# A change to a kernel

A Trainium2 kernel in raw Bass. Each change is traced through the code before it is run; then its result is given, and at the end why.

## The inputs

From the reference program:

~~~python
kernel_name = 'mk_gnn_resnorm_d2_gnn_r8_8b49ae'
~~~

The reference program's inputs, by name, type and shape:

~~~text
x: float32 [12500, 64]
src: int32 [400000]
dst: int32 [400000]
edge_attr_32: float32 [400000, 32]
L0_gnn_W1n: float32 [64, 128]
L0_gnn_b1n: float32 [128]
L0_gnn_W2n: float32 [128, 64]
L0_gnn_b2n: float32 [64]
L0_gnn_W1e: float32 [32, 64]
L0_gnn_b1e: float32 [64]
L0_gnn_W2e: float32 [64, 64]
L0_gnn_b2e: float32 [64]
L0_gnn_res_w: float32 [1]
L0_gnn_dp_scale: float32 [1]
L0_gnn_gamma: float32 [64]
L0_gnn_beta: float32 [64]
L1_gnn_W: float32 [64, 64]
L1_gnn_b: float32 [64]
~~~

## The kernel

This version passes the check below. Parts that the changes do not touch are left out, as marked.

~~~python
import concourse.bass as bass
from concourse import mybir
from contextlib import ExitStack
def gnn_two_layers(nc, x, src, dst, edge_attr, W1n, b1n, W2n, b2n, W1e, b1e, W2e, b2e,
                   res_w, dp_scale, gamma, beta, W, b, out):
    f32, i32, bf16 = mybir.dt.float32, mybir.dt.int32, mybir.dt.bfloat16
    ALU, ACT, AX = mybir.AluOpType, mybir.ActivationFunctionType, mybir.AxisListType
    P = 128
    N, D = x.shape
    E, DE = edge_attr.shape
    HN = W1n.shape[1]
    EPS = 1e-5
    SLOPE = 0.1
    K = 25
    GE = K * P
    G = E // GE
    assert G * GE == E and HN == P and D == 64 and DE == 32
    B = -(-N // P)
    NL = N - (B - 1) * P
    R = D + 2
    Q = 4
    S = -(-K // Q)
    W_OF = [min(Q, K - Q * s) for s in range(S)]
    BIAS = 2 * S
# ... lines 25 to 31 stand in the diff
            return ctx.enter_context(nc.sbuf_tensor(name, shape, dt))
        def sem(name):
            return ctx.enter_context(nc.semaphore(name))
# ... lines 35 to 65 stand in the diff
        upper_f = sb("upper_f", [P, P])
        counts_T = sb("counts_T", [P, P])
        ones_b = sb("ones_b", [P, P], bf16)
        zeros_b = sb("zeros_b", [1, 512], bf16)
        assert (Q + 1) * B <= 512
        ones_f = sb("ones_f", [1, P])
        w1n = sb("w1n", [P, 2, P])
        w2n = sb("w2n", [P, D])
        b1n_c = sb("b1n_c", [P, 1])
        b2n_r = sb("b2n_r", [1, D])
# ... lines 76 to 82 stand in the diff
        gam = sb("gam", [P, D])
        bet = sb("bet", [P, D])
        scl = sb("scl", [P, 2])
        scale = sb("scale", [P, 1])
        mean = sb("mean", [P, BP])
# ... lines 88 to 102 stand in the diff
        s_wzero = sem("weight_tiles_zeroed")
        s_load = sem("weights_loaded")
# ... lines 105 to 108 left out
        s_rngd = sem("ranges_made")
        s_rngst = sem("ranges_stored")
        s_rngld = [sem("dst_ranges_loaded"), sem("src_ranges_loaded")]
# ... lines 112 to 120 left out
        s_ea = [sem(f"edge_features_in{q}") for q in range(2)]
        s_idx = [sem(f"src_indices_in{q}") for q in range(2)]
        s_ix6 = sem("dst_indices_copied")
        s_tp = sem("edge_transposed")
        s_tc = sem("edge_transpose_copied")
        s_l1 = sem("edge_layer1_done")
# ... lines 127 to 132 stand in the diff
        s_hist = sem("buckets_counted")
        s_total = sem("bucket_totals_ready")
# ... lines 135 to 142 stand in the diff
        s_m4 = [sem(f"node_marks{i}") for i in range(S)]
        s_u4 = [sem(f"node_marks_used{i}") for i in range(S)]
# ... lines 145 to 147 left out
        s_ob4 = sem("buckets_marked_again")
        s_pa = sem("ranks_ready")
        s_pl = sem("places_of_blocks_added")
        s_run = sem("next_places_advanced")
        s_pm = sem("ranks_picked")
        s_pr = sem("positions_summed")
        s_pi = sem("positions_rounded")
# ... lines 155 to 157 left out
        s_free5 = sem("stage5_group_summed")
        s_g2 = sem("hop_rows_made")
        s_g2st = sem("hop_rows_stored")
        s_rows6 = [sem(f"hop_rows_gathered{q}") for q in range(2)]
        s_free6 = sem("stage6_group_summed")
# ... lines 163 to 166 left out
        s_hT = sem("h2_transposed")
        s_hTs = sem("h2_transpose_copied")
        s_lin = sem("last_product_done")
        s_res = sem("residual_added")
        s_fin = sem("output_made")
        s_out = sem("output_stored")
# ... lines 173 to 179 stand in the diff
        def step(g, s):
            return g * S + s
        def through(n):
# ... lines 183 to 188 stand in the diff
            for i in range(apart):
                body(i, 2 * i, 0)
# ... lines 191 to 196 left out
        def over_groups(e, body, apart=0):
            over(e, G, body, apart)
# ... lines 199 to 246 stand in the diff
        @block.sync
        def _(e):
            e.dma_start(dst_g[0:G, :], dst.rearrange("(g e) -> g e", e=GE)).then_inc(s_dg, 16)
# ... lines 250 to 252 left out
            e.dma_start(X[0:NL, B - 1, :], x[(B - 1) * P:N, :]).then_inc(s_xld, 16)
            for i_sb, i_dr in ((src_i, src), (dst_i, dst)):
# ... lines 255 to 265 stand in the diff
                slot = ea[:, q, 0:4, :].rearrange("p k f -> p (k f)").rearrange("p (b f) -> p b f", b=2)
                if isinstance(j, int) and j == NP - 1:
# ... lines 268 to 311 left out
        def _(e):
            e.memset(ident[:, :], 0.0).then_inc(s_fill, 1)
            e.memset(upper_f[:, :], 1.0).then_inc(s_fill, 1)
            e.memset(ones_b[:, :], 1.0).then_inc(s_fill, 1)
            e.memset(zeros_b[:, :], 0.0)
            e.memset(ones_f[:, :], 1.0)
            for q in range(2):
# ... lines 319 to 325 stand in the diff
            e.iota(thr[:, 1:2], [[0, 1]], base=GE - 1, channel_multiplier=GE, **lanes)
            e.wait_ge(s_fill, 3)
            e.affine_select(out=ident[:, :], in_=ident[:, :], compare_op=ALU.not_equal, fill=1.0,
                            base=0, pattern=[[-1, P]], channel_multiplier=1)
            e.affine_select(out=upper[:, :], in_=ones_b[:, :], compare_op=ALU.is_gt, fill=0.0,
                            base=0, pattern=[[1, P]], channel_multiplier=-1)
# ... lines 332 to 366 left out
        @block.scalar
        def _(e):
# ... lines 369 to 375 stand in the diff
                     (gam[:, :], row_of(gamma, P)), (bet[:, :], row_of(beta, P)),
                     (scl[:, 0:1], row_of(dp_scale, P)), (scl[:, 1:2], row_of(res_w, P))]
# ... lines 378 to 380 left out
            for to, of in loads:
                e.dma_start(to, of).then_inc(s_load, 16)
# ... lines 383 to 385 left out
            def node_copies(i, j, q):
                e.wait_ge(s_xT, pair_through(j))
                e.wait_ge(s_n1, pair_through(j - 2))
                nc.scalar.activation(eaT[:, q, :], bank[0][:, q * P:(q + 1) * P],
                                     ACT.Copy).then_inc(s_xTs, 1)
                e.wait_ge(s_n1, pair_through(j))
                e.wait_ge(s_nl, pair_through(j - 2))
                nc.scalar.activation(hb[:, q, :], bank[1 + q][:, 0:2 * P], ACT.Identity,
                                     bias=b1n_c[:, :]).then_inc(s_nb, 1)
# ... lines 395 to 416 stand in the diff
                nc.scalar.activation(std[:, :], var[:, :], ACT.Sqrt).then_inc(s_dev, 1)
            for n in range(3):
                deviation(n)
            e.sem_inc(s_rec, 1)
            def rows_out(i, g, q):
                if not isinstance(i, int) or i > 0:
                    e.wait_ge(s_sc[q], i * (16 * K))
# ... lines 424 to 444 left out
            def h2_copies(i, j, q):
                e.wait_ge(s_hT, pair_through(j))
                e.wait_ge(s_lin, pair_through(j - 2))
                nc.scalar.activation(eaT[:, q, :], bank[0][:, q * P:(q + 1) * P],
                                     ACT.Copy).then_inc(s_hTs, 1)
            over(e, NP, h2_copies)
# ... lines 451 to 465 stand in the diff
            e.wait_ge(s_load, 16 * N_LOADS)
            def node_network(i, j, q):
                e.wait_ge(s_xr[q], (i + 1) * 16 if not (isinstance(j, int) and j == NP - 1) else (i + 2) * 16)
# ... lines 469 to 480 left out
                for h in range(2):
                    o = bank[3 + q][:, h * D:(h + 1) * D]
                    nc.tensor.matmul(o, ones_f[:, :], b2n_r[:, :], start=True, stop=False)
                    mm = nc.tensor.matmul(o, hl[:, q, h * P:(h + 1) * P], w2n[:, :], start=False, stop=True)
# ... lines 485 to 549 stand in the diff
                e.wait_ge(s_rec, g + 1)
                for c in range(4):
                    nc.tensor.matmul(bank[c][:, :], ones_b[0:1, :], zeros_b[:, :], start=True, stop=False)
# ... lines 553 to 558 stand in the diff
                            mm = nc.tensor.matmul(bank[k // 8][:, (k % 8) * D:(k % 8 + 1) * D], OH[:, k, :],
                                                  U[:, bass.ds(blk, 1), :].rearrange("p a f -> p (a f)"),
                                                  start=False, stop=False)
                        mm.then_inc(s_u4[s], 1)
                    e.reg_add(seen4, seen4, 1)
                for c in range(4):
                    mm = nc.tensor.matmul(bank[c][:, :], ones_b[0:1, :], zeros_b[:, :], start=False, stop=True)
                mm.then_inc(s_sel, 1)
                for s in range(S):
# ... lines 568 to 592 stand in the diff
            e.wait_ge(s_wTs, 1)
            def last_product(i, j, q):
                e.wait_ge(s_h2, pair_through(j))
                e.wait_ge(s_hTs, pair_through(j - 2))
                nc.tensor.transpose(bank[0][:, q * P:(q + 1) * P],
                                    hb[:, q, 0:P], ident[:, :]).then_inc(s_hT, 1)
# ... lines 599 to 605 left out
                mm.then_inc(s_lin, 1)
            over(e, NP, last_product)
        @block.vector
        def _(e):
            done = [0]
            def link(ins):
# ... lines 612 to 622 stand in the diff
                e.sem_inc(v.added, 1)
# ... lines 624 to 628 left out
            nc.vector.memset(ea[:, :, :, :], 0.0).then_inc(s_wzero, 1)
            e.wait_ge(s_dg, 16)
# ... lines 631 to 638 stand in the diff
                e.wait_ge(s_n2, pair_through(j - 2))
                nc.vector.scalar_tensor_tensor(out=hl[:, q, :], in0=hb[:, q, :], scalar=SLOPE,
                                               in1=hb[:, q, :], op0=ALU.mult, op1=ALU.max).then_inc(s_nl, 1)
                e.wait_ge(s_n2, pair_through(j))
                nc.vector.tensor_copy(U[:, bass.ds(j * 2, 2), :],
# ... lines 644 to 684 stand in the diff
            def norm(t, to, squares, n):
# ... lines 686 to 706 left out
            link(nc.vector.tensor_tensor(U[:, :, :], U[:, :, :], bet[:, :].unsqueeze(1).to_broadcast(wide), ALU.add))
# ... lines 708 to 725 stand in the diff
                by_tile = dst_row[:, q, :].rearrange("p (e k) -> p k e", k=K)
# ... lines 727 to 732 stand in the diff
                                                node_id[:, bass.ds(blk, 1)], None,
                                                ALU.is_equal).then_inc(s_m4[s], 1)
                    e.reg_add(seen4, seen4, 1)
# ... lines 736 to 763 stand in the diff
            over_groups(e, marks_and_places)
            e.wait_ge(s_rngld[1], 16)
            def keep_and_mark(i, g, q):
                e.wait_ge(s_m[q], (i + 1) * 16)
                nc.vector.tensor_copy(src_cols(g).unsqueeze(2), msg[:, q, :, D:D + 1].bitcast(i32))
# ... lines 769 to 787 stand in the diff
                h2 = hb[:, q, 0:P].rearrange("p (b f) -> p b f", f=D)
                e.wait_ge(s_hT, pair_through(j - 2))
                nc.vector.tensor_tensor(h2, H[:, pair, :], U[:, pair, :], ALU.add).then_inc(s_ha, 1)
                e.wait_ge(s_ha, j + 1)
                nc.vector.tensor_tensor(h2, h2, dinv[:, pair].unsqueeze(2).to_broadcast([P, 2, D]),
                                        ALU.mult).then_inc(s_h2, 1)
# ... lines 794 to 818 left out
~~~

## The check

Each version is built for the chip and then run in the instruction-level simulator with its race detector on. The run must end, and the outputs must be finite and agree with the reference within bounds. A version can fail by a data race, a semaphore race, a deadlock, NaN or inf, wrong values, a read of memory that it has not written, or a refusal by the build. The simulator fills memory that was never written with NaN and refuses most reads of bytes that still belong to an earlier tile. The race detector takes semaphore waits and drains, with what follows from them, as order. Queue order serves between TensorE's matmuls and transposes, except in the row-tile case below; on another engine it does not order a compute instruction's write after an earlier compute instruction's read, whatever the distance. It also counts as data races, when nothing orders them, two engines on one PSUM bank and 32-partition quadrant, reads included; two matmuls from different row tiles of one tiling mode into one bank and quadrant; and two Pool instructions in which different Q7 cores both read or both write the same 16 partitions, the cores being counted from each operand's start partition. A wait on an engine's compute instruction covers its earlier compute instructions. Most reads of SBUF or PSUM bytes last written under another tensor's name are refused, padding included.

## Change 1, to the kernel above

~~~diff
--- before.py
+++ after.py
@@ -25,7 +25,7 @@
     BP = B
     NP = B // 2
     assert B % 2 == 0 and NP % 2 == 1
-    assert B * Q <= 512
+    assert B * Q <= 512 and S == 7 and G % 2 == 1 and B < 128
     ctx = ExitStack()
     with ctx:
         def sb(name, shape, dt=f32):
@@ -35,31 +35,32 @@
         node_rows = nc.dram_tensor("node_rows", [BP * P, D], f32).ap()
         hop_rows = nc.dram_tensor("hop_rows", [BP * P, D], f32).ap()
         sorted_rows = nc.dram_tensor("sorted_rows", [E, R], f32).ap()
-        range_dram = nc.dram_tensor("range_dram", [4, P], i32).ap()
+        range_dram = nc.dram_tensor("range_dram", [2, P], i32).ap()
         X = sb("X", [P, BP, D])
-        TAB_W = max(B * (D + 1), 2 * GE)
+        TAB_W = max((B + 1) * (D + 1), 2 * GE)
         tab = sb("tab", [P, TAB_W])
         agg0 = tab[:, 0:B * (D + 1)].rearrange("p (b f) -> p b f", f=D + 1)
         dst_row = tab[:, 0:2 * GE].bitcast(i32).rearrange("p (q e) -> p q e", q=2)
         U = sb("U", [P, BP, D])
-        H = sb("H", [P, BP, D])
+        H_all = sb("H", [P, B + 1, D])
+        H = H_all[:, 0:B, :]
         src_i = sb("src_i", [P, G, K], i32)
         dst_i = sb("dst_i", [P, G, K], i32)
         ea = sb("ea", [P, 2, K, DE])
-        eaT = sb("eaT", [P, 2, P])
-        hb = sb("hb", [P, 2, 2 * P])
-        hl = sb("hl", [P, 2, 2 * P])
+        eaT = sb("eaT", [P, 4, P])
+        hb = sb("hb", [P, 4, 2 * P])
+        hl = sb("hl", [P, 4, 2 * P])
         rows = sb("rows", [P, 2, K, D])
         msg = sb("msg", [P, 2, K, R])
         OH = sb("OH", [P, K, P])
-        ob = sb("ob", [P, 2, Q, B], bf16)
-        rank_w = sb("rank_w", [P, Q, B])
+        ob = sb("ob", [P, 3, Q, B], bf16)
+        rank_w = sb("rank_w", [P, 3, Q, B])
         idx = sb("idx", [P, 2, K], i32)
         bucket = sb("bucket", [P, 2, K], i32)
         pos_f = sb("pos_f", [P, 2, K])
         pos_i = sb("pos_i", [P, 2, K], i32)
         iota_n = sb("iota_n", [P, P])
-        block0 = sb("block0", [P, BP])
+        block0 = sb("block0", [P, B + 1])
         node_id = sb("node_id", [P, BP])
         ident = sb("ident", [P, P])
         upper = sb("upper", [P, P], bf16)
@@ -76,7 +77,9 @@
         w1e = sb("w1e", [P, 2, P])
         w2e = sb("w2e", [P, 2, D])
         b1e_c = sb("b1e_c", [P, 1])
-        b2e_r = sb("b2e_r", [1, D])
+        b2e_f = sb("b2e_f", [3, D])
+        b2e_p = sb("b2e_p", [3, 3, D], bf16)
+        b2e_3 = sb("b2e_3", [3, D], bf16)
         w_sb = sb("w_sb", [D, 2, D])
         wT = sb("wT", [P, 2, D])
         b_r = sb("b_r", [1, D])
@@ -88,15 +91,15 @@
         var = sb("var", [P, BP])
         std = sb("std", [P, BP])
         dinv = sb("dinv", [P, BP])
-        count_b = sb("count_b", [P, B])
-        base_b = sb("base_b", [P, B])
+        place = sb("place", [P, 2, B])
         thr = sb("thr", [P, 2])
         cmp_w = sb("cmp_w", [P, 2, B])
         rng_f = sb("rng_f", [P, 2])
         rng_i = sb("rng_i", [P, 2], i32)
         dst_g = OH[:, :, :].rearrange("p k e -> p (k e)").bitcast(i32)
-        rng_d = sb("rng_d", [1, 4, P], i32)
-        bank = [ctx.enter_context(nc.psum_tensor(f"bank{i}", [P, 512], f32)) for i in range(8)]
+        rng_d = sb("rng_d", [1, 2, P], i32)
+        bank = [ctx.enter_context(nc.psum_tensor(f"bank{i}", [P, 512], f32)) for i in range(6)]
+        sums = ctx.enter_context(nc.psum_tensor("sums", [P, 2, 512], f32))
         s_turn = {k: sem(f"{k}_turns") for k in ("sync", "gpsimd", "vector")}
         s_fill = sem("fills_landed")
         s_const = sem("constants_made")
@@ -127,6 +130,7 @@
         s_eb = sem("edge_bias_done")
         s_lk = sem("edge_leaky_done")
         s_l2 = sem("edge_layer2_done")
+        s_b3 = sem("edge_bias_parts_made")
         s_msg = sem("messages_made")
         s_bk = sem("bucket_ids_made")
         s_ob = sem("buckets_marked")
@@ -135,8 +139,7 @@
         s_rows = [[sem(f"rows_gathered{q}_{s}") for s in range(S)] for q in range(2)]
         s_var = sem("variance_made")
         s_dev = sem("deviation_made")
-        s_cT = sem("counts_transposed")
-        s_cTs = sem("counts_transpose_copied")
+        s_cT = sem("counts_spread")
         s_bases = sem("bases_summed")
         s_g1 = sem("stage3_done")
         s_row = [sem(f"dst_row_in{q}") for q in range(2)]
@@ -173,7 +176,7 @@
         class Visits:
             def __init__(self, tag):
                 self.marks = [sem(f"{tag}_marks{s}") for s in range(S)]
-                self.summed = [sem(f"{tag}_summed{s}") for s in range(S)]
+                self.used = [sem(f"{tag}_used{s}") for s in range(S)]
                 self.added = sem(f"{tag}_added")
         v2, v5, v6 = Visits("dst"), Visits("src1"), Visits("src2")
         block = ctx.enter_context(nc.Block())
@@ -183,6 +186,16 @@
             return n + (1 + BIAS)
         def before(g, s):
             return step(g, s) - (1 if s == 0 else 2)
+        def before4(g, s):
+            return step(g, s) - (4 if s >= 4 else 7 if s == 3 else 3)
+        def hidden(s):
+            return bank[1 + s % 2]
+        def edge_out(s):
+            return bank[3 + s % 2]
+        def ahead(g, q, s):
+            if s < S:
+                return g, q, s
+            return None if isinstance(g, int) and g == G - 1 else (g + 1, 1 - q, s - S)
         def tiles(s):
             return slice(Q * s, Q * s + W_OF[s])
         def over(e, count, body, apart=0):
@@ -199,48 +212,75 @@
         def pair_through(j):
             return j + 3
         def block_range(e, g, which):
-            lo = e.value_load(rng_d[0:1, which, bass.ds(g, 1)], min_val=0, max_val=B - 1)
-            hi = e.value_load(rng_d[0:1, which + 1, bass.ds(g, 1)], min_val=0, max_val=B - 1)
-            return lo, hi
+            both = e.value_load(rng_d[0:1, which, bass.ds(g, 1)], min_val=0, max_val=257 * (B - 1))
+            return (e.snap(both & 255, min_val=0, max_val=B - 1),
+                    e.snap(both >> 8, min_val=0, max_val=B - 1))
         N_LOADS = 21
         src_flat = src_i[:, :, :].rearrange("p g k -> p (g k)")
         dst_flat = dst_i[:, :, :].rearrange("p g k -> p (g k)")
-        H_flat = H[:, :, :].rearrange("p b f -> p (b f)")
+        H_flat = H_all[:, :, :].rearrange("p b f -> p (b f)")
         def src_cols(g):
             return src_flat[:, bass.ds(g * K, K)]
         def dst_cols(g):
             return dst_flat[:, bass.ds(g * K, K)]
-        def mark_and_add(e, v, seen, g, which, ids, table, width):
+        def a_block(value):
+            return nc.s_assert_within(value, 0, B - 1, skip_runtime_bounds_check_because=
+                                      "the ranges hold block numbers of the nodes of edges")
+        def mark_and_add(e, v, regs, g, q, which, ids, table, width):
+            seen, last_blk, last_row = regs
             lo, hi = block_range(e, g, which)
-            with e.Fori(lo, hi + 1) as blk:
+            with e.Fori(lo, hi + 1, 2) as blk:
                 n = e.snap(seen)
-                for s in range(S):
-                    w = W_OF[s]
-                    e.wait_ge(v.summed[s], n + 1)
-                    nc.vector.scalar_tensor_tensor(
-                        out=OH[:, tiles(s), :],
-                        in0=ids[:, bass.ds(g * K + Q * s, w)].unsqueeze(2).to_broadcast([P, w, P]),
-                        scalar=block0[:, bass.ds(blk, 1)],
-                        in1=iota_n[:, :].unsqueeze(1).to_broadcast([P, w, P]),
-                        op0=ALU.subtract, op1=ALU.is_equal).then_inc(v.marks[s], 1)
-                e.wait_ge(v.summed[S - 1], n + 2)
-                e.wait_ge(v.added, n + 1)
-                part = table[:, bass.ds(blk * width, width)]
-                nc.vector.tensor_tensor(part, part, bank[5][:, 0:width], ALU.add).then_inc(v.added, 1)
+                blk = a_block(blk)
+                for half in range(2):
+                    for s in range(S):
+                        w = W_OF[s]
+                        e.wait_ge(v.used[s], n * 2 + (half + 1))
+                        nc.vector.scalar_tensor_tensor(
+                            out=OH[:, tiles(s), :],
+                            in0=ids[:, bass.ds(g * K + Q * s, w)].unsqueeze(2).to_broadcast([P, w, P]),
+                            scalar=block0[:, bass.ds(blk + half, 1)],
+                            in1=iota_n[:, :].unsqueeze(1).to_broadcast([P, w, P]),
+                            op0=ALU.subtract, op1=ALU.is_equal).then_inc(v.marks[s], 1)
+                    if half == 0:
+                        add_last(e, v, n, last_blk, last_row, table, width)
+                e.reg_mov(last_row, q)
+                e.reg_mov(last_blk, blk)
                 e.reg_add(seen, seen, 1)
-        def sum_by_node(e, v, seen, g, which, data):
+        def add_last(e, v, n, last_blk, last_row, table, width):
+            first = e.snap(last_blk, min_val=0, max_val=B - 1) * width
+            row = sums[:, bass.ds(e.snap(last_row, min_val=0, max_val=1), 1), 0:2 * width]
+            e.wait_ge(v.used[S - 1], n * 2 + 1)
+            e.wait_ge(v.added, n + 1)
+            part = table[:, bass.ds(first, 2 * width)]
+            nc.vector.tensor_tensor(part, part, row.rearrange("p a f -> p (a f)"), ALU.add)\
+                .then_inc(v.added, 1)
+        def sum_by_node(e, v, regs, g, q, which, data):
+            seen, free = regs
             lo, hi = block_range(e, g, which)
             width = data.shape[2]
-            with e.Fori(lo, hi + 1) as blk:
+            e.reg_add(free, seen, 1)
+            with e.Fori(lo, hi + 1, 2):
                 n = e.snap(seen)
-                e.wait_ge(v.added, n + 1)
-                for s in range(S):
-                    e.wait_ge(v.marks[s], n + 1)
-                    for k in range(Q * s, Q * s + W_OF[s]):
-                        mm = nc.tensor.matmul(bank[5][:, 0:width], OH[:, k, :], data[:, k, :],
-                                              start=(k == 0), stop=(k == K - 1))
-                    mm.then_inc(v.summed[s], 1)
+                e.wait_ge(v.added, e.snap(free))
+                for half in range(2):
+                    for s in range(S):
+                        e.wait_ge(v.marks[s], n * 2 + (half + 1))
+                        for k in range(Q * s, Q * s + W_OF[s]):
+                            mm = nc.tensor.matmul(sums[:, q, half * width:(half + 1) * width],
+                                                  OH[:, k, :], data[:, k, :],
+                                                  start=(k == 0), stop=(k == K - 1))
+                        mm.then_inc(v.used[s], 1)
                 e.reg_add(seen, seen, 1)
+                e.reg_add(free, seen, 2)
+        def group_summed(signal):
+            nc.tensor.matmul(bank[5][0:1, 0:1], ones_b[0:1, 0:1], zeros_b[:, 0:1], start=True, stop=True)\
+                .then_inc(signal, 1)
+        def open_sums(e, v, width):
+            for s in range(S - 1):
+                e.sem_inc(v.used[s], 1)
+            nc.tensor.matmul(sums[:, 1, 0:2 * width], ones_b[0:1, :], zeros_b[:, 0:2 * width],
+                             start=True, stop=True).then_inc(v.used[S - 1], 1)
         def row_of(v, n):
             return v.rearrange("(a n) -> a n", a=1) if n is None else \
                 v.rearrange("(a n) -> a n", a=1).to_broadcast([n, v.shape[0]])
@@ -255,11 +295,10 @@
                 e.dma_start(i_sb[:, :, :], i_dr.rearrange("(g p k) -> p g k", p=P, k=K)).then_inc(s_ids, 16)
             def spread_ranges(n):
                 e.wait_ge(s_rngd, n + 1)
-                e.dma_start(range_dram[2 * n:2 * n + 2, 0:G].rearrange("a g -> g a"), rng_i[0:G, :],
-                            allow_slow_non_contiguous=True).then_inc(s_rngst, 16)
+                e.dma_start(range_dram[n:n + 1, 0:G].rearrange("a g -> g a"), rng_i[0:G, 0:1])\
+                    .then_inc(s_rngst, 16)
                 e.wait_ge(s_rngst, 16 * (n + 1))
-                e.dma_start(rng_d[0:1, 2 * n:2 * n + 2, 0:G],
-                            range_dram[2 * n:2 * n + 2, 0:G].unsqueeze(0)).then_inc(s_rngld[n], 16)
+                e.dma_start(rng_d[0:1, n, 0:G], range_dram[n:n + 1, 0:G]).then_inc(s_rngld[n], 16)
             spread_ranges(0)
             def load_pair(i, j, q):
                 e.wait_ge(s_xT, pair_through(j - 2))
@@ -319,7 +358,7 @@
                 e.memset(msg[:, q, :, :], 1.0)
             small = dict(channel_multiplier=0, allow_small_or_imprecise_dtypes=True)
             e.iota(iota_n[:, :], [[1, P]], base=0, **small)
-            e.iota(block0[:, :], [[P, B]], base=0, **small)
+            e.iota(block0[:, :], [[P, B + 1]], base=0, **small)
             lanes = dict(allow_small_or_imprecise_dtypes=True)
             e.iota(node_id[:, :], [[P, B]], base=0, channel_multiplier=1, **lanes)
             e.iota(thr[:, 0:1], [[0, 1]], base=0, channel_multiplier=GE, **lanes)
@@ -369,7 +408,7 @@
             e.wait_ge(s_wzero, 1)
             loads = [(w1n[0:D, 0, :], W1n), (w1n[D:P, 1, :], W1n), (w2n[:, :], W2n),
                      (b1n_c[:, :], b1n.rearrange("(n a) -> n a", a=1)), (b2n_r[:, :], row_of(b2n, None)),
-                     (w2e[0:D, 0, :], W2e), (w2e[D:P, 1, :], W2e), (b2e_r[:, :], row_of(b2e, None)),
+                     (w2e[0:D, 0, :], W2e), (w2e[D:P, 1, :], W2e), (b2e_f[:, :], row_of(b2e, 3)),
                      (b1e_c[0:D, :], b1e.rearrange("(n a) -> n a", a=1)),
                      (b1e_c[D:P, :], b1e.rearrange("(n a) -> n a", a=1)),
                      (w_sb[:, 0, :], W), (w_sb[:, 1, :], W), (b_r[:, :], row_of(b, None)),
@@ -395,22 +434,28 @@
             over(e, NP, node_copies)
             e.sem_inc(s_tc, BIAS)
             e.sem_inc(s_eb, BIAS)
+            def copy_transpose(g, s):
+                w = W_OF[s] * DE
+                e.wait_ge(s_tp, through(step(g, s)))
+                e.wait_ge(s_l1, through(before4(g, s)))
+                nc.scalar.activation(eaT[0:w, s % 4, :], bank[0][0:w, 0:P], ACT.Copy).then_inc(s_tc, 1)
+            def add_bias(g, s):
+                parts, cols = (P, 2 * P) if W_OF[s] == Q else (D, P)
+                e.wait_ge(s_l1, through(step(g, s)))
+                e.wait_ge(s_lk, through(before4(g, s)))
+                nc.scalar.activation(hb[0:parts, s % 4, 0:cols], hidden(s)[0:parts, 0:cols],
+                                     ACT.Identity, bias=b1e_c[0:parts, :]).then_inc(s_eb, 1)
+            copy_transpose(0, 0)
+            copy_transpose(0, 1)
+            add_bias(0, 0)
+            copy_transpose(0, 2)
+            add_bias(0, 1)
             def edge_copies(i, g, q):
-                def copy_transpose(s):
-                    w = W_OF[s] * DE
-                    e.wait_ge(s_tp, through(step(g, s)))
-                    e.wait_ge(s_l1, through(before(g, s)))
-                    nc.scalar.activation(eaT[0:w, s % 2, :], bank[0][0:w, (s % 2) * P:(s % 2 + 1) * P],
-                                         ACT.Copy).then_inc(s_tc, 1)
-                copy_transpose(0)
                 for s in range(S):
-                    if s + 1 < S:
-                        copy_transpose(s + 1)
-                    parts, cols = (P, 2 * P) if W_OF[s] == Q else (D, P)
-                    e.wait_ge(s_l1, through(step(g, s)))
-                    e.wait_ge(s_lk, through(before(g, s)))
-                    nc.scalar.activation(hb[0:parts, s % 2, 0:cols], bank[1 + s % 2][0:parts, 0:cols],
-                                         ACT.Identity, bias=b1e_c[0:parts, :]).then_inc(s_eb, 1)
+                    if (t := ahead(g, q, s + 3)) is not None:
+                        copy_transpose(t[0], t[2])
+                    if (t := ahead(g, q, s + 2)) is not None:
+                        add_bias(t[0], t[2])
             over_groups(e, edge_copies)
             def deviation(n):
                 e.wait_ge(s_var, n + 1)
@@ -451,15 +496,14 @@
             deviation(3)
         @block.tensor
         def _(e):
-            seen, seen4, seen5, seen6 = (e.alloc_register(f"pe_visits{n}") for n in (2, 4, 5, 6))
-            for r in (seen, seen4, seen5, seen6):
+            regs2, regs5, regs6 = ([e.alloc_register(f"pe_{name}{n}") for name in ("seen", "free")]
+                                   for n in (2, 5, 6))
+            seen4 = e.alloc_register("pe_seen4")
+            for r in (regs2[0], regs5[0], regs6[0], seen4):
                 e.reg_mov(r, 0)
             for s_of, n in ((s_xT, 2), (s_n1, 2), (s_n2, 2), (s_tp, BIAS), (s_l1, BIAS), (s_l2, BIAS),
-                            (s_hist, BIAS), (s_pa, BIAS), (s_hT, 2), (s_lin, 2)):
+                            (s_hist, BIAS), (s_pa, BIAS), (s_free5, 2), (s_free6, 2), (s_hT, 2), (s_lin, 2)):
                 e.sem_inc(s_of, n)
-            for v in (v2, v5, v6):
-                for s in range(S):
-                    e.sem_inc(v.summed[s], 1)
             for s in range(S):
                 e.sem_inc(s_u4[s], 1)
             e.wait_ge(s_const, 1)
@@ -485,65 +529,69 @@
                 mm.then_inc(s_n2, 1)
             over(e, NP, node_network)
             e.wait_ge(s_rngld[0], 16)
-            nc.tensor.matmul(bank[6][:, 0:B], ones_b[0:1, :], zeros_b[:, 0:B], start=True, stop=False)
+            open_sums(e, v2, D + 1)
+            nc.tensor.matmul(bank[5][0:B, 0:1], ones_b[0:1, 0:B], zeros_b[:, 0:1], start=True, stop=False)
+            def transpose(g, q, s):
+                w = W_OF[s] * DE
+                e.wait_ge(s_tc, through(step(g, s) - 1))
+                nc.tensor.transpose(bank[0][0:w, 0:P],
+                                    ea[:, q, tiles(s), :].rearrange("p k f -> p (k f)"), ident[:, :])\
+                    .then_inc(s_tp, 1)
+            def layer1(g, s):
+                e.wait_ge(s_tc, through(step(g, s)))
+                e.wait_ge(s_eb, through(before(g, s)))
+                o = hidden(s)
+                if W_OF[s] == Q:
+                    for h in range(2):
+                        mm = nc.tensor.matmul(o[:, h * P:(h + 1) * P], w1e[:, h, :], eaT[:, s % 4, :],
+                                              start=True, stop=True)
+                else:
+                    mm = nc.tensor.matmul(o[0:D, 0:P], w1e[0:DE, 0, 0:D], eaT[0:DE, s % 4, :],
+                                          start=True, stop=True)
+                mm.then_inc(s_l1, 1)
+            def layer2(g, s):
+                w = W_OF[s]
+                e.wait_ge(s_lk, through(step(g, s)))
+                e.wait_ge(s_msg, through(before(g, s)))
+                o = edge_out(s)
+                nc.tensor.matmul(o[:, 0:w * D], ones_b[0:3, :],
+                                 b2e_3[:, :].unsqueeze(1).to_broadcast([3, w, D]), start=True, stop=False)
+                if w == Q:
+                    for h in range(2):
+                        mm = nc.tensor.matmul(o[:, h * P:(h + 1) * P], hl[:, s % 4, h * P:(h + 1) * P],
+                                              w2e[:, :, :].rearrange("p t f -> p (t f)"),
+                                              start=False, stop=(h == 1))
+                else:
+                    mm = nc.tensor.matmul(o[:, 0:D], hl[0:D, s % 4, 0:P], w2e[0:D, 0, :],
+                                          start=False, stop=True)
+                mm.then_inc(s_l2, 1)
+            e.wait_ge(s_b3, 1)
+            e.wait_ge(s_ea[0], 16)
+            transpose(0, 0, 0)
+            transpose(0, 0, 1)
+            layer1(0, 0)
+            transpose(0, 0, 2)
+            layer1(0, 1)
             def edge_network(i, g, q):
-                def transpose(s):
-                    w = W_OF[s] * DE
-                    e.wait_ge(s_tc, through(before(g, s)))
-                    nc.tensor.transpose(bank[0][0:w, (s % 2) * P:(s % 2 + 1) * P],
-                                        ea[:, q, tiles(s), :].rearrange("p k f -> p (k f)"), ident[:, :])\
-                        .then_inc(s_tp, 1)
-                def layer1(s):
-                    e.wait_ge(s_tc, through(step(g, s)))
-                    e.wait_ge(s_eb, through(before(g, s)))
-                    o = bank[1 + s % 2]
-                    if W_OF[s] == Q:
-                        for h in range(2):
-                            mm = nc.tensor.matmul(o[:, h * P:(h + 1) * P], w1e[:, h, :], eaT[:, s % 2, :],
-                                                  start=True, stop=True)
-                    else:
-                        mm = nc.tensor.matmul(o[0:D, 0:P], w1e[0:DE, 0, 0:D], eaT[0:DE, s % 2, :],
-                                              start=True, stop=True)
-                    mm.then_inc(s_l1, 1)
-                def layer2(s):
-                    w = W_OF[s]
-                    e.wait_ge(s_lk, through(step(g, s)))
-                    e.wait_ge(s_msg, through(before(g, s)))
-                    o = bank[3 + s % 2]
-                    nc.tensor.matmul(o[:, 0:w * D], ones_f[:, :],
-                                     b2e_r[:, :].unsqueeze(1).to_broadcast([1, w, D]), start=True, stop=False)
-                    if w == Q:
-                        for h in range(2):
-                            mm = nc.tensor.matmul(o[:, h * P:(h + 1) * P], hl[:, s % 2, h * P:(h + 1) * P],
-                                                  w2e[:, :, :].rearrange("p t f -> p (t f)"),
-                                                  start=False, stop=(h == 1))
-                    else:
-                        mm = nc.tensor.matmul(o[:, 0:D], hl[0:D, s % 2, 0:P], w2e[0:D, 0, :],
-                                              start=False, stop=True)
-                    mm.then_inc(s_l2, 1)
-                e.wait_ge(s_ea[q], (i + 1) * 16)
-                transpose(0)
-                layer1(0)
-                transpose(1)
                 for s in range(S):
-                    if s + 1 < S:
-                        layer1(s + 1)
-                    if s + 2 < S:
-                        transpose(s + 2)
-                    layer2(s)
+                    if (t := ahead(g, q, s + 3)) is not None:
+                        if t[2] == 0:
+                            e.wait_ge(s_ea[1 - q], (i + 1 + q) * 16)
+                        transpose(*t)
+                    if (t := ahead(g, q, s + 2)) is not None:
+                        layer1(t[0], t[2])
+                    layer2(g, s)
                     e.wait_ge(s_ob, through(step(g, s)))
                     for k in range(W_OF[s]):
-                        mm = nc.tensor.matmul(bank[6][:, 0:B], ones_b[:, :], ob[:, s % 2, k, :],
+                        mm = nc.tensor.matmul(bank[5][0:B, 0:1], ob[:, s % 2, k, :], ones_b[:, 0:1],
                                               start=False, stop=False)
                     mm.then_inc(s_hist, 1)
-                sum_by_node(e, v2, seen, g, 0, msg[:, q, :, 0:D + 1])
+                sum_by_node(e, v2, regs2, g, q, 0, msg[:, q, :, 0:D + 1])
             over_groups(e, edge_network)
-            nc.tensor.matmul(bank[6][:, 0:B], ones_b[0:1, :], zeros_b[:, 0:B], start=False, stop=True)\
+            nc.tensor.matmul(bank[5][0:B, 0:1], ones_b[0:1, 0:B], zeros_b[:, 0:1], start=False, stop=True)\
                 .then_inc(s_total, 1)
             e.wait_ge(s_cT, 1)
-            nc.tensor.transpose(bank[7][0:B, 0:P], count_b[:, :], ident[:, :]).then_inc(s_cT, 1)
-            e.wait_ge(s_cTs, 1)
-            nc.tensor.matmul(bank[6][:, 0:B], counts_T[0:B, :], upper_f[0:B, 0:B], start=True, stop=True)\
+            nc.tensor.matmul(bank[4][:, 0:B], counts_T[0:B, :], upper_f[0:B, 0:B], start=True, stop=True)\
                 .then_inc(s_bases, 1)
             e.wait_ge(s_g1, 1)
             def select_rows(i, g, q):
@@ -553,6 +601,7 @@
                 lo, hi = block_range(e, g, 0)
                 with e.Fori(lo, hi + 1) as blk:
                     n = e.snap(seen4)
+                    blk = a_block(blk)
                     for s in range(S):
                         e.wait_ge(s_m4[s], n + 1)
                         for k in range(Q * s, Q * s + W_OF[s]):
@@ -568,25 +617,30 @@
                     w = W_OF[s]
                     rank = bank[4 + s % 2][:, 0:(Q + 1) * B].rearrange("p (k b) -> p k b", b=B)
                     e.wait_ge(s_ob4, through(step(g, s)))
-                    e.wait_ge(s_run, through(before(g, s)))
+                    e.wait_ge(s_pl, through(before(g, s)))
                     nc.tensor.matmul(rank[:, 0:w + 1, :], ones_b[0:1, :], zeros_b[:, 0:(w + 1) * B],
                                      start=True, stop=False)
                     for k in range(w):
-                        nc.tensor.matmul(rank[:, k, :], upper[:, :], ob[:, s % 2, k, :],
+                        nc.tensor.matmul(rank[:, k, :], upper[:, :], ob[:, s % 3, k, :],
                                          start=False, stop=False)
                         n = w - k
                         mm = nc.tensor.matmul(rank[:, k + 1:w + 1, :], ones_b[:, :],
-                                              ob[:, s % 2, k:k + 1, :].to_broadcast([P, n, B]),
+                                              ob[:, s % 3, k:k + 1, :].to_broadcast([P, n, B]),
                                               start=False, stop=(k == w - 1))
                     mm.then_inc(s_pa, 1)
             over_groups(e, select_rows)
             e.wait_ge(s_rngld[1], 16)
+            open_sums(e, v5, D)
             def sum_sorted(i, g, q):
-                sum_by_node(e, v5, seen5, g, 2, msg[:, q, :, 0:D])
+                sum_by_node(e, v5, regs5, g, q, 1, msg[:, q, :, 0:D])
+                group_summed(s_free5)
             over_groups(e, sum_sorted)
+            e.wait_ge(s_g2, 1)
+            open_sums(e, v6, D)
             def sum_hop(i, g, q):
                 e.wait_ge(s_rows6[q], (i + 1) * (16 * K))
-                sum_by_node(e, v6, seen6, g, 2, rows[:, q, :, :])
+                sum_by_node(e, v6, regs6, g, q, 1, rows[:, q, :, :])
+                group_summed(s_free6)
             over_groups(e, sum_hop)
             nc.tensor.transpose(bank[3][:, 0:D], w_sb[:, :, :].rearrange("p a f -> p (a f)"),
                                 ident[0:D, 0:D]).then_inc(s_wT, 1)
@@ -612,11 +666,20 @@
                 done[0] += 1
                 ins.then_inc(s_dv, 1)
                 e.wait_ge(s_dv, done[0])
-            seen, seen4, seen5, seen6 = (e.alloc_register(f"dve_visits{n}") for n in (2, 4, 5, 6))
-            for r in (seen, seen4, seen5, seen6):
+            regs2, regs5, regs6 = ([e.alloc_register(f"dve_{name}{n}") for name in ("seen", "blk", "row")]
+                                   for n in (2, 5, 6))
+            seen4 = e.alloc_register("dve_seen4")
+            for r in (*regs2[:2], *regs5[:2], *regs6[:2], seen4):
                 e.reg_mov(r, 0)
+            for r in (regs2[2], regs5[2], regs6[2]):
+                e.reg_mov(r, 1)
+            def pack_ranges(low_high):
+                link(nc.vector.scalar_tensor_tensor(
+                    out=rng_f[0:G, 0:1], in0=low_high[0:G, 1:2], scalar=256.0, in1=low_high[0:G, 0:1],
+                    op0=ALU.mult, op1=ALU.add))
+                nc.vector.tensor_copy(rng_i[0:G, 0:1], rng_f[0:G, 0:1]).then_inc(s_rngd, 1)
             for s_of, n in ((s_nl, 2), (s_nc, 2), (s_lk, BIAS), (s_msg, BIAS), (s_ob, BIAS), (s_ob4, BIAS),
-                            (s_pl, BIAS), (s_run, BIAS), (s_pm, BIAS), (s_pr, BIAS), (s_pi, 2), (s_free5, 2), (s_free6, 2),
+                            (s_pl, BIAS), (s_run, BIAS), (s_pm, BIAS), (s_pr, BIAS), (s_pi, 2),
                             (s_h2, 2), (s_res, 2)):
                 e.sem_inc(s_of, n)
             for v in (v2, v5, v6):
@@ -631,8 +694,8 @@
             link(nc.vector.tensor_reduce(rng_f[0:G, 0:1], dst_g[0:G, :], AX.X, ALU.min))
             link(nc.vector.tensor_reduce(rng_f[0:G, 1:2], dst_g[0:G, :], AX.X, ALU.max))
             link(nc.vector.tensor_copy(rng_i[0:G, :], rng_f[0:G, :]))
-            nc.vector.tensor_scalar(rng_i[0:G, :], rng_i[0:G, :], 7, None, ALU.arith_shift_right)\
-                .then_inc(s_rngd, 1)
+            link(nc.vector.tensor_scalar(rng_i[0:G, :], rng_i[0:G, :], 7, None, ALU.arith_shift_right))
+            pack_ranges(rng_i)
             link(nc.vector.memset(tab[:, :], 0.0))
             def node_values(i, j, q):
                 e.wait_ge(s_nb, pair_through(j))
@@ -644,41 +707,56 @@
                                       bank[3 + q][:, 0:2 * D].rearrange("p (b f) -> p b f", f=D))\
                     .then_inc(s_nc, 1)
             over(e, NP, node_values)
+            e.wait_ge(s_load, 16 * N_LOADS)
+            e.wait_ge(s_const, 1)
+            for part in range(3):
+                link(nc.vector.tensor_copy(b2e_p[:, part, :], b2e_f[:, :]))
+                link(nc.vector.tensor_tensor(b2e_f[:, :], b2e_f[:, :], b2e_p[:, part, :], ALU.subtract))
+            link(nc.vector.tensor_scalar(b2e_3[:, :], b2e_p[:, 0, :], ident[0:3, 0:1], None, ALU.mult))
+            for part in range(1, 3):
+                link(nc.vector.scalar_tensor_tensor(
+                    out=b2e_3[:, :], in0=b2e_p[:, part, :], scalar=ident[0:3, part:part + 1],
+                    in1=b2e_3[:, :], op0=ALU.mult, op1=ALU.add))
+            e.sem_inc(s_b3, 1)
             e.wait_ge(s_ids, 32)
-            e.wait_ge(s_const, 1)
             e.wait_ge(s_rngld[0], 16)
-            def mark_buckets(s, q, signal):
+            def mark_buckets(s, q, signal, depth=2):
                 w = W_OF[s]
-                nc.vector.tensor_tensor(ob[:, s % 2, 0:w, :],
+                nc.vector.tensor_tensor(ob[:, s % depth, 0:w, :],
                                         bucket[:, q, tiles(s)].unsqueeze(2).to_broadcast([P, w, B]),
                                         iota_n[:, 0:B].unsqueeze(1).to_broadcast([P, w, B]),
                                         ALU.is_equal).then_inc(signal, 1)
+            def leaky(g, s):
+                parts, cols = (P, 2 * P) if W_OF[s] == Q else (D, P)
+                e.wait_ge(s_eb, through(step(g, s)))
+                e.wait_ge(s_l2, through(before4(g, s)))
+                nc.vector.scalar_tensor_tensor(
+                    out=hl[0:parts, s % 4, 0:cols], in0=hb[0:parts, s % 4, 0:cols], scalar=SLOPE,
+                    in1=hb[0:parts, s % 4, 0:cols], op0=ALU.mult, op1=ALU.max).then_inc(s_lk, 1)
+            leaky(0, 0)
             def messages(i, g, q):
-                def leaky(s):
-                    parts, cols = (P, 2 * P) if W_OF[s] == Q else (D, P)
-                    e.wait_ge(s_eb, through(step(g, s)))
-                    e.wait_ge(s_l2, through(before(g, s)))
-                    nc.vector.scalar_tensor_tensor(
-                        out=hl[0:parts, s % 2, 0:cols], in0=hb[0:parts, s % 2, 0:cols], scalar=SLOPE,
-                        in1=hb[0:parts, s % 2, 0:cols], op0=ALU.mult, op1=ALU.max).then_inc(s_lk, 1)
+                def message(s):
+                    w = W_OF[s]
+                    e.wait_ge(s_l2, through(step(g, s)))
+                    e.wait_ge(s_rows[q][s], (i + 1) * (16 * w))
+                    nc.vector.tensor_tensor(msg[:, q, tiles(s), 0:D],
+                                            edge_out(s)[:, 0:w * D].rearrange("p (k f) -> p k f", f=D),
+                                            rows[:, q, tiles(s), :], ALU.mult).then_inc(s_msg, 1)
                 nc.vector.tensor_scalar(bucket[:, q, :], src_cols(g), 7, None,
                                         ALU.arith_shift_right).then_inc(s_bk, 1)
                 e.wait_ge(s_bk, g + 1)
-                leaky(0)
                 for s in range(S):
-                    w = W_OF[s]
-                    if s + 1 < S:
-                        leaky(s + 1)
+                    if (t := ahead(g, q, s + 1)) is not None:
+                        leaky(t[0], t[2])
                     e.wait_ge(s_hist, through(before(g, s)))
                     mark_buckets(s, q, s_ob)
-                    e.wait_ge(s_l2, through(step(g, s)))
-                    e.wait_ge(s_rows[q][s], (i + 1) * (16 * w))
-                    nc.vector.tensor_tensor(msg[:, q, tiles(s), 0:D],
-                                            bank[3 + s % 2][:, 0:w * D].rearrange("p (k f) -> p k f", f=D),
-                                            rows[:, q, tiles(s), :], ALU.mult).then_inc(s_msg, 1)
-                mark_and_add(e, v2, seen, g, 0, dst_flat, tab, D + 1)
+                    if s > 0:
+                        message(s - 1)
+                message(S - 1)
+                mark_and_add(e, v2, regs2, g, q, 0, dst_flat, tab, D + 1)
             over_groups(e, messages)
-            e.wait_ge(v2.added, e.snap(seen) + 1)
+            add_last(e, v2, e.snap(regs2[0]), regs2[1], regs2[2], tab, D + 1)
+            e.wait_ge(v2.added, e.snap(regs2[0]) + 2)
             wide = [P, B, D]
             def spread(t):
                 return t.unsqueeze(2).to_broadcast(wide)
@@ -708,18 +786,16 @@
             link(nc.vector.tensor_tensor(U[:, :, :], U[:, :, :], X[:, :, :], ALU.add))
             norm(U[:, :, :], X[:, :, :], H[:, :, :], 2)
             nc.vector.tensor_tensor(U[:, :, :], X[:, :, :], spread(dinv[:, :]), ALU.mult)
-            nc.vector.memset(H[:, :, :], 0.0)
+            nc.vector.memset(H_all[:, :, :], 0.0)
             e.wait_ge(s_total, 1)
-            nc.vector.tensor_copy(count_b[:, :], bank[6][:, 0:B]).then_inc(s_cT, 1)
-            e.wait_ge(s_cT, 2)
-            nc.vector.tensor_copy(counts_T[0:B, :], bank[7][0:B, 0:P]).then_inc(s_cTs, 1)
+            nc.vector.tensor_copy(counts_T[0:B, :], bank[5][0:B, 0:1].to_broadcast([B, P])).then_inc(s_cT, 1)
             e.wait_ge(s_bases, 1)
-            link(nc.vector.tensor_copy(base_b[:, :], bank[6][:, 0:B]))
+            link(nc.vector.tensor_copy(place[:, 0, :], bank[4][:, 0:B]))
             for a in range(2):
-                link(nc.vector.tensor_scalar(cmp_w[0:G, a, 0:B - 1], base_b[0:G, 1:B], thr[0:G, a:a + 1],
+                link(nc.vector.tensor_scalar(cmp_w[0:G, a, 0:B - 1], place[0:G, 0, 1:B], thr[0:G, a:a + 1],
                                              None, ALU.is_le))
             link(nc.vector.tensor_reduce(rng_f[0:G, :], cmp_w[0:G, :, 0:B - 1], AX.X, ALU.add))
-            nc.vector.tensor_copy(rng_i[0:G, :], rng_f[0:G, :]).then_inc(s_rngd, 1)
+            pack_ranges(rng_f)
             e.sem_inc(s_g1, 1)
             def marks_and_places(i, g, q):
                 e.wait_ge(s_row[q], (i + 1) * 16)
@@ -727,6 +803,7 @@
                 lo, hi = block_range(e, g, 0)
                 with e.Fori(lo, hi + 1) as blk:
                     n = e.snap(seen4)
+                    blk = a_block(blk)
                     for s in range(S):
                         e.wait_ge(s_u4[s], n + 1)
                         nc.vector.tensor_scalar(OH[:, tiles(s), :], by_tile[:, tiles(s), :],
@@ -736,28 +813,39 @@
                 nc.vector.tensor_scalar(bucket[:, q, :], src_cols(g), 7, None,
                                         ALU.arith_shift_right).then_inc(s_bk4, 1)
                 e.wait_ge(s_bk4, g + 1)
-                e.wait_ge(s_pa, through(before(g, 0)))
-                mark_buckets(0, q, s_ob4)
-                for s in range(S):
+                e.wait_ge(s_pr, through(step(g, 0) - 1))
+                mark_buckets(0, q, s_ob4, 3)
+                def add_places(s):
                     w = W_OF[s]
-                    if s + 1 < S:
-                        e.wait_ge(s_pa, through(before(g, s + 1)))
-                        mark_buckets(s + 1, q, s_ob4)
                     rank = bank[4 + s % 2][:, 0:(Q + 1) * B].rearrange("p (k b) -> p k b", b=B)
+                    now, after = place[:, (q + s) % 2, :], place[:, (q + s + 1) % 2, :]
                     e.wait_ge(s_pa, through(step(g, s)))
                     e.wait_ge(s_run, through(step(g, s) - 1))
-                    e.wait_ge(s_pr, through(step(g, s) - 1))
-                    nc.vector.tensor_tensor(rank_w[:, 0:w, :], rank[:, 0:w, :],
-                                            base_b[:, :].unsqueeze(1).to_broadcast([P, w, B]),
+                    e.wait_ge(s_pl, through(step(g, s) - 1))
+                    nc.vector.tensor_tensor(after, now, rank[:, w, :], ALU.add).then_inc(s_run, 1)
+                    e.wait_ge(s_pr, through(step(g, s) - 3))
+                    nc.vector.tensor_tensor(rank_w[:, s % 3, 0:w, :], rank[:, 0:w, :],
+                                            now.unsqueeze(1).to_broadcast([P, w, B]),
                                             ALU.add).then_inc(s_pl, 1)
+                def pick_place(s):
+                    r = rank_w[:, s % 3, 0:W_OF[s], :]
                     e.wait_ge(s_pl, through(step(g, s)))
-                    nc.vector.tensor_tensor(base_b[:, :], base_b[:, :], rank[:, w, :],
-                                            ALU.add).then_inc(s_run, 1)
-                    nc.vector.tensor_tensor(rank_w[:, 0:w, :], rank_w[:, 0:w, :], ob[:, s % 2, 0:w, :],
-                                            ALU.mult).then_inc(s_pm, 1)
+                    nc.vector.tensor_tensor(r, r, ob[:, s % 3, 0:W_OF[s], :], ALU.mult).then_inc(s_pm, 1)
+                def sum_place(s):
                     e.wait_ge(s_pm, through(step(g, s)))
-                    nc.vector.tensor_reduce(pos_f[:, q, tiles(s)], rank_w[:, 0:w, :], AX.X, ALU.add)\
-                        .then_inc(s_pr, 1)
+                    nc.vector.tensor_reduce(pos_f[:, q, tiles(s)], rank_w[:, s % 3, 0:W_OF[s], :], AX.X,
+                                            ALU.add).then_inc(s_pr, 1)
+                for s in range(S + 2):
+                    if s < S:
+                        add_places(s)
+                    if s + 1 < S:
+                        if s + 1 >= 3:
+                            e.wait_ge(s_pm, through(step(g, s + 1) - 3))
+                        mark_buckets(s + 1, q, s_ob4, 3)
+                    if 1 <= s <= S:
+                        pick_place(s - 1)
+                    if s >= 2:
+                        sum_place(s - 2)
                 e.wait_ge(s_pr, through(step(g, S - 1)))
                 e.wait_ge(s_rec, g + 2)
                 nc.vector.tensor_copy(pos_i[:, q, :], pos_f[:, q, :]).then_inc(s_pi, 1)
@@ -769,19 +857,19 @@
                 nc.vector.tensor_copy(dst_cols(g).unsqueeze(2), msg[:, q, :, D + 1:R].bitcast(i32))\
                     .then_inc(s_srt, 1)
                 e.wait_ge(s_srt, g + 1)
-                mark_and_add(e, v5, seen5, g, 2, src_flat, H_flat, D)
-                e.sem_inc(s_free5, 1)
+                mark_and_add(e, v5, regs5, g, q, 1, src_flat, H_flat, D)
             over_groups(e, keep_and_mark)
-            e.wait_ge(v5.added, e.snap(seen5) + 1)
+            add_last(e, v5, e.snap(regs5[0]), regs5[1], regs5[2], H_flat, D)
+            e.wait_ge(v5.added, e.snap(regs5[0]) + 2)
             link(nc.vector.tensor_tensor(H[:, :, :], H[:, :, :], U[:, :, :], ALU.add))
             link(nc.vector.tensor_tensor(H[:, :, :], H[:, :, :], spread(dinv[:, :]), ALU.mult))
             link(nc.vector.tensor_tensor(U[:, :, :], H[:, :, :], spread(dinv[:, :]), ALU.mult))
-            nc.vector.memset(H[:, :, :], 0.0).then_inc(s_g2, 1)
+            nc.vector.memset(H_all[:, :, :], 0.0).then_inc(s_g2, 1)
             def mark_hop(i, g, q):
-                mark_and_add(e, v6, seen6, g, 2, src_flat, H_flat, D)
-                e.sem_inc(s_free6, 1)
+                mark_and_add(e, v6, regs6, g, q, 1, src_flat, H_flat, D)
             over_groups(e, mark_hop)
-            e.wait_ge(v6.added, e.snap(seen6) + 1)
+            add_last(e, v6, e.snap(regs6[0]), regs6[1], regs6[2], H_flat, D)
+            e.wait_ge(v6.added, e.snap(regs6[0]) + 2)
             e.sem_inc(s_turn["vector"], 1)
             def h2_and_residual(i, j, q):
                 pair = bass.ds(j * 2, 2)
~~~

### Trace

1. Hunks in order.
 - Asserts S == 7, G odd, B < 128.
 - `range_dram` [2,P]; `tab`, `H_all`, `block0` gain one block; `eaT`, `hb`, `hl` get 4 slots; `ob`, `rank_w` get 3.
 - `b2e_f`, `b2e_p`, `b2e_3` replace `b2e_r`; `place` [P,2,B] replaces `count_b`, `base_b`; `rng_d` [1,2,P]; 6 banks plus `sums` [P,2,512].
 - `s_b3` new, `s_cTs` gone, `summed` becomes `used`; helpers `before4`, `hidden`, `edge_out`, `ahead`.
 - Packed `block_range`; two blocks per visit in `mark_and_add` and `sum_by_node`; `add_last`, `group_summed`, `open_sums`.
 - Range DMAs store one column.
 - ScalarE, TensorE and VectorE edge pipelines run up to 3, 3 and 1 steps ahead across groups.
 - Histogram moves to `bank[5][0:B, 0:1]`; bases move to bank 4.
 - Stage 4 splits into `add_places`, `pick_place`, `sum_place`.
 - `s_free5`, `s_free6` are now raised by TensorE; `s_g2` is waited on by TensorE.

2. Space. PSUM: 6 x 2 KiB + 4 KiB = 16 KiB, exactly 8 banks. SBUF growth is about 1 KiB (`eaT`), 2 + 2 KiB (`hb`, `hl`), under 1 KiB (`ob`), about 3 KiB (`rank_w`), and small pieces. G, and so the total, is not worked out here. The asserts cap B at 102.

3. Slots of four. Steps 0..6 use slots 0,1,2,3,0,1,2. Steps 4 to 6 reuse a slot 4 back; steps 0 to 2 of the next group reuse 4 to 6, which is 3 back; step 3 is 7 back. `before4` gives 4, 3, 7 exactly. Initial values: through(-3) = 12 and through(-7) = 8, both at most 14, so they pass at once. Is `hb[0]` free of the node stage then? `add_bias(0,0)` waits on `s_l1`; TensorE raised that after its node products, which waited on `s_nl`. Ordered.

4. Bank 0 now has one slot. `e.wait_ge(s_tc, through(step(g, s) - 1))` makes each transpose follow the previous copy. Hidden banks: step 6 and next step 0 share bank 1, and `before(g, 0)` is step-1. Bank 3's last node reader is a VectorE copy ahead of `leaky(0, 0)`; `layer2` waits on `s_lk`, so it is covered.

5. Can the lookahead deadlock? At TensorE s=5, `layer1` of next step 0 wants `s_eb` for step 6. ScalarE issues that at s=4, after `copy_transpose` of step 7, whose transpose TensorE issued at s=4; its `s_lk` need is step 2, from VectorE iteration 1. `layer2(s)` needs `leaky(s)`, issued in iteration s-1, and message s-2, issued in iteration s-1. `s_ob` for s follows `leaky(s+1)`, which needs `layer1(s+1)` from TensorE iteration s-1. `message(S - 1)` precedes the marks and TensorE's `layer2(6)` precedes the sums. No cycle. Prologues: copy0, copy1, bias0, copy2, bias1 against t0, t1, l0, t2, l1 match.

6. Loads. For q=0 the next group has pair index i: (i+1)*16. For q=1 it is i+1: (i+2)*16. `(i + 1 + q) * 16` gives both. With G odd, `ahead` returns None in the final q=0 body, on an integer g. The release of `ea` slots is in left-out lines.

7. Bias. `b2e_f` holds 3 equal rows; three bf16 parts are peeled off, and ident column `part` keeps part p on row p. `ones_b[0:3, :]` sums them, nearly to fp32. `s_load` and `s_const` are waited for first, every op is linked, then `s_b3`. All operands start at partition 0.

8. Visit counters. After `open_sums` every `used` is 1. Visit 0: half 0 waits 1, half 1 waits 2, raised by TensorE's half 0. `add_last` at visit n waits `used[6]` >= 2n+1, the end of visit n-1, and `added` >= n+1. Visit 0 adds `sums[:, 1]`, which the zero matmul wrote. Final call: n is the total, and the last wait n+2 is met by its own increment.

9. Does TensorE overwrite a row not yet added? Inside a group, visit n waits `added` >= n+2, and that increment reads visit n-1's row. VectorE marks half 0 and adds without needing visit n's sums, so it moves. At a group's first visit the row was last used by group g-2; its add came in group g-1's first visit m <= n-1, giving `added` m+2 <= n+1, the value waited for. Group 1's use of row 1 waits at least 2, past the zero-row read. The two rows are different banks, so a read beside a write does not collide.

10. Edges. blk <= hi <= B-1, so `block0` index reaches B and the table slice ends at (B+1)*width; both were enlarged. An extra block outside the group has empty marks and adds 0. `H_all` is memset whole.

11. Early `sem_inc(v.used[s])` is a sequencer increment and by itself proves no completion of TensorE's earlier matmuls. Could VectorE overwrite `OH` under stage 4's matmuls? Its last `add_places` waited on `s_pa`, raised by matmuls behind those reads. For v6, the v5 final add waited on `used[6]`. The `H_all` memset is ordered before v6 adds, since TensorE waits on `s_g2` before raising `used`. `msg[q]` in stage 2: the preceding group's first `add_last` waited for its readers.

12. Histogram: `ob` stationary [P,B] times ones gives [B,1]; the broadcast copy equals the old transposed counts. Bank 5 has no other user before `s_total`. Bank 4 for the bases follows `s_cT`, which covers the messages; the linked `place` copy precedes `s_g1`. `group_summed` writes bank 5 only after VectorE's marks, hence after its rank reads; every short-row matmul starts at row 0.

13. Stage 4. `place`: g=0 ends with after = index 1, and g=1 starts with q+s = 1. Writing `after` waits `s_pl` of step-1, its last reader, and `s_run` step-1 covers the RAW. `rank_w` waits `s_pr` 3 back; the 6-to-0 reuse of slot 0 is closed by the group's opening `s_pr` step-1. For `ob` s+1 >= 3 waits `s_pm`, while TensorE's reads were covered by an earlier `s_pa`. `s_pl` comes after the `s_run` op, so TensorE's wait covers both bank reads.

14. Ranges. 256*hi+lo is exact in fp32 and unpacks by `& 255` and `>> 8`. `rng_i` is rewritten after `s_rngld[0]`. The store pairs a [G,1] destination with a [G,1] source, equal in count and order.

15. `s_free5`: TensorE's increment follows its reads and the marks, which follow VectorE's `s_srt` wait on the copies out of `msg`. That covers both readers.

16. No fault follows from printed lines. The riskiest new access is the delayed read of `sums` beside TensorE's next visit, closed by `e.wait_ge(v.added, e.snap(free))`. Residual doubt sits in the unseen loads. The forecast is that it passes.

Verdict before the run: it passes the check (chance of passing: 75 in 100).

### Result

The version passed the check.

## Why change 1 passed

A near version failed with a data race:

~~~text
RaceCondition: Single-core race (core 0)
WRITE(msg) without proper synchronization with prior op READ(msg) which is PE instruction #29024, but this WRITE is only synchronized with PE instructions through #29023. The current op is SDMA packets on HWDGE queue of SP (qSPDynamicHW) engines 0,1,2,3,4,5,6,7,8,9,10,11,12,13,14,15 (#437 on engine 0).
Prior Instruction I-2774 :  PE Matmult wait:S[src1_marks0]>=R[PE_tmp_2771] out=[dt.float32@sums_set+64:[[1024, 128], [1, 64]]] in=[dt.float32@msg_set:[[3300, 128], [1, 64]], dt.float32@OH_set:[[3200, 128], [1, 128]]] start_tensor_calc=True stop_tensor_calc=False tile_size=(128, 128) tile_position=(0, 0) 
[cut]
~~~

From that version to this one (the hunks that bear on the fault; 2 others are left out):

~~~diff
--- before.py
+++ after.py
@@ -274,4 +274,7 @@
                 e.reg_add(seen, seen, 1)
                 e.reg_add(free, seen, 2)
+        def group_summed(signal):
+            nc.tensor.matmul(bank[5][0:1, 0:1], ones_b[0:1, 0:1], zeros_b[:, 0:1], start=True, stop=True)\
+                .then_inc(signal, 1)
         def open_sums(e, v, width):
             for s in range(S - 1):
@@ -500,5 +503,5 @@
                 e.reg_mov(r, 0)
             for s_of, n in ((s_xT, 2), (s_n1, 2), (s_n2, 2), (s_tp, BIAS), (s_l1, BIAS), (s_l2, BIAS),
-                            (s_hist, BIAS), (s_pa, BIAS), (s_hT, 2), (s_lin, 2)):
+                            (s_hist, BIAS), (s_pa, BIAS), (s_free5, 2), (s_free6, 2), (s_hT, 2), (s_lin, 2)):
                 e.sem_inc(s_of, n)
             for s in range(S):
@@ -631,4 +634,5 @@
             def sum_sorted(i, g, q):
                 sum_by_node(e, v5, regs5, g, q, 1, msg[:, q, :, 0:D])
+                group_summed(s_free5)
             over_groups(e, sum_sorted)
             e.wait_ge(s_g2, 1)
@@ -675,5 +680,5 @@
                 nc.vector.tensor_copy(rng_i[0:G, 0:1], rng_f[0:G, 0:1]).then_inc(s_rngd, 1)
             for s_of, n in ((s_nl, 2), (s_nc, 2), (s_lk, BIAS), (s_msg, BIAS), (s_ob, BIAS), (s_ob4, BIAS),
-                            (s_pl, BIAS), (s_run, BIAS), (s_pm, BIAS), (s_pr, BIAS), (s_pi, 2), (s_free5, 2), (s_free6, 2),
+                            (s_pl, BIAS), (s_run, BIAS), (s_pm, BIAS), (s_pr, BIAS), (s_pi, 2),
                             (s_h2, 2), (s_res, 2)):
                 e.sem_inc(s_of, n)
@@ -854,5 +859,4 @@
                 e.wait_ge(s_srt, g + 1)
                 mark_and_add(e, v5, regs5, g, q, 1, src_flat, H_flat, D)
-                e.sem_inc(s_free5, 1)
             over_groups(e, keep_and_mark)
             add_last(e, v5, e.snap(regs5[0]), regs5[1], regs5[2], H_flat, D)
~~~

The easiest place to break is the release of `msg` for the next sorted load. Before the change VectorE waited inside every visit on `v.summed[S - 1]` for that visit's sums, so its `e.sem_inc(s_free5, 1)` came after TensorE's reads.

Now `add_last` waits only for `n * 2 + 1`, the end of the previous visit. VectorE's last mark wait is `used[6]` at `n * 2 + 2`, the end of half 0. VectorE can therefore leave a group while TensorE still reads `msg` for half 1.

The near version still released from VectorE. Its message names a `msg` read with `out=sums_set+64`, `[1, 64]` and start True: half 1, k = 0. The SP DMA write was synchronized only through #29023, likely half 0's last matmul.

This version drops that increment and issues `group_summed(s_free5)` behind the group's matmuls. The Trainium skill's TensorE page says matmuls complete in program order, so its increment covers those reads. The marks TensorE waited for follow VectorE's `s_srt` wait, so the copies out of `msg` are covered too. The initial 2 moved to TensorE. `s_free6` has the same form; its race was not run. The waits on both semaphores are left out.

On a chip. No chip run of this version is shown, and a pass in the simulator leaves that open.

The trace in hindsight. The forecast was right. Step 15 decided it, though it does not say why VectorE's own release had become too early, and step 16 calls the `sums` rows the riskiest access, not this release.

Step 3 takes the wrong argument in "through(-7) = 8": the sum is right, but `before4(0, 3)` is 3 - 7 = -4, so the value waited for is through(-4) = 11. The first four waits are 12, 13, 14 and 11, all at most 14, so its conclusion stands.

Step 2's unformed SBUF total is settled for this build. Step 6 left the release of `ea` to lines left out; step 15 rests on unseen waiters of `s_free5`.

To carry over. When a deferred add removes a consumer's wait for the current sums, check each buffer release that engine signals; the increment must follow the last reader, here TensorE's half 1 matmuls.
